# A change to a kernel

A Trainium2 kernel in raw Bass. Each change is traced through the code before it is run; then its result is given, and at the end why.

## The inputs

From the reference program:

~~~python
kernel_name = 'mk_pixart_resid_d1_seqx_r8_62c9c3'
~~~

The reference program's inputs, by name, type and shape:

~~~text
x: float32 [16, 128, 128]
ctx_1024: float32 [16, 128, 128]
cond_1024: float32 [16, 128]
L0_xcond_fusion_W: float32 [128, 256]
L0_xcond_fusion_b: float32 [128]
L0_xcond_ln_gamma: float32 [128]
L0_xcond_ln_beta: float32 [128]
L0_ffn_gate_w: float32 [128, 8]
L0_ffn_w1: float32 [8, 128, 512]
L0_ffn_w2: float32 [8, 512, 128]
~~~

## The kernel

This version passes the check below. Parts that the changes do not touch are left out, as marked.

~~~python
from contextlib import ExitStack
import concourse.bass as bass
from concourse import mybir
ALU = mybir.AluOpType
ACT = mybir.ActivationFunctionType
F32 = mybir.dt.float32
F32R = mybir.dt.float32r
BF16 = mybir.dt.bfloat16
U32 = mybir.dt.uint32
AX_X = mybir.AxisListType.X
P = 128
B = 16
H = 128
CH = 4
TPC = B // CH
N = TPC * P
L = 4
E = 8
F = 512
FC = F // P
UNITS = 2 * CH
NB = 3
BLK = 40
DUMMY = BLK - 2 * B
REG = B * P + P
RW = H + 2
DEST, WGT = H, H + 1
Q = 8
LN_EPS = 1e-5
CLAMP_LO = 1e-8
CLAMP_HI = 1.0 - 1e-8
def after(engine, semaphore, count):
    if not (isinstance(count, int) and count <= 0):
        engine.wait_ge(semaphore, count)
def program(nc, x, ctx_w, cond, fusion_w, fusion_b, ln_gamma, ln_beta, gate_w, w1, w2, out, rows, yrows):
    with ExitStack() as stack:
        def sb(name, shape, dt=F32):
            return stack.enter_context(nc.sbuf_tensor(name, shape, dt))
        def sem(name):
            return stack.enter_context(nc.semaphore(name))
        banks = [stack.enter_context(nc.psum_tensor(f"bank{i}", [P, 512], F32)) for i in range(8)]
        pU, pC, pR = banks[0:2], banks[2:4], banks[6:8]
        pV, pX = banks[4], banks[5]
        post_bank = [pX, pU[0], pX, pU[1]]
        xt = sb("x_tokens", [P, B, H])
        x2 = sb("x2", [P, B, H])
        x0 = x2
        x0T = sb("x_normed_T", [P, CH * N])
        ident = sb("ident", [P, P])
        cmat = sb("centering", [P, P])
        before = sb("tokens_before", [P, P], BF16)
# ... lines 52 to 67 left out
        fwt_raw = sb("fwt_raw", [P, 2, H])
        fwt_g = sb("fwt_g", [P, 2, H])
        fb_row = sb("fb_row", [1, H])
        fbias = sb("fbias", [P, H])
        gw = sb("gate_w", [P, E])
        wst = sb("w_stage", [P, 2, F])
        w1s = sb("w1_split", [P, E, 2, F], F32R)
        w2s = sb("w2_split", [P, E, FC, 2, P], F32R)
        stats = sb("stats", [P, B, 6])
        mv = sb("mv", [P, B, 2])
        vpe = sb("vpe", [P, B])
        rs0 = sb("rs0", [P, B])
        mhalf = sb("minus_half", [P, TPC])
        warm = sb("table_warm_up", [P, 1])
        T1 = sb("tanh_u", [P, NB, N])
        T2 = sb("tanh_mhalf_u", [P, NB, N])
        Ab = sb("decay", [P, NB, N])
        Bb = sb("drive", [P, NB, N])
        R = sb("resid", [P, NB, N])
        CS = sb("cent", [P, NB, N])
        SQ = sb("sq", [P, NB, N])
        ve = sb("var_eps", [P, NB, TPC])
        rs = sb("rstd", [P, NB, TPC])
        n = sb("n", [P, 2, CH * N])
        yall = n[:].rearrange("p d (c t) -> p (d c t)", c=CH).rearrange("p (c t k h) -> p c t k h", c=CH, t=TPC, k=2)
        xr = sb("routed_rows", [P, 2, B, RW])
        pad = sb("pad_rows", [P, E + DUMMY, RW])
        top8 = sb("sorted_logits", [P, TPC, E])
# ... lines 96 to 105 left out
        M = sb("chosen", [P, B, E], BF16)
# ... lines 107 to 128 left out
        yb = T2[:, 0:2, :].rearrange("p t (q h) -> p (t q) h", q=Q // 2)
        s_ldw, s_ldc, s_ldf, s_ldg = (sem(s) for s in ("w_loaded", "cols_loaded", "fusion_loaded", "gate_loaded"))
        s_ldx = [sem(f"x_loaded{c}") for c in range(CH)]
        s_lde = [sem(f"experts_loaded{c}") for c in range(2)]
        s_high, s_split, s_padw = sem("weights_high"), sem("weights_split"), sem("pads_written")
        s_const, s_dve, s_pool = sem("constants_ready"), sem("vector_step"), sem("pool_step")
        s_st, s_x0, s_xt, s_tr = sem("stats0"), sem("x0_normed"), sem("x0T_ready"), sem("transposed")
        s_prep, s_wt, s_rs0 = sem("prep_products"), sem("prep_copied"), sem("rstd0_ready")
        s_u, s_t, s_b, s_a, s_a0 = sem("u"), sem("t"), sem("b"), sem("a"), sem("a0")
        s_clip, s_s, s_r, s_c, s_cs, s_sq = sem("clipped"), sem("s"), sem("r"), sem("c"), sem("cs"), sem("sq")
        s_v, s_ve, s_p, s_rb, s_n = sem("v"), sem("ve"), sem("p"), sem("rb"), sem("n_ready")
        s_f, s_x2, s_st2, s_xn, s_tr2, s_xt2, s_xr = (sem(v) for v in
            ("fused", "x2_ready", "stats2", "xn", "tr2", "xt2", "xr"))
        s_lg, s_gap, s_exp, s_m, s_pos, s_slot = (sem(v) for v in ("lg", "gap", "exp", "m", "pos", "slots"))
        s_weights, s_msum = sem("weights_ready"), sem("chunk_counted")
        s_pads, s_scat, s_cnt, s_tab = sem("pads_stored"), sem("scattered"), sem("counted"), sem("table_ready")
        s_xb = [sem(f"xb{q}") for q in range(Q)]
        s_sc = [sem(f"y_scattered{q}") for q in range(Q)]
        s_xtr, s_xh, s_xl, s_up, s_g, s_gtr, s_gh, s_gl, s_dn, s_y, s_meta = (sem(v) for v in
            ("xtr", "xh", "xl", "up", "g_ready", "gtr", "gh", "gl", "down", "y", "meta"))
        s_ylow = sem("y_low_ready")
        s_yl = [sem(f"yl{c}") for c in range(CH)]
        s_sum, s_fin, s_out = sem("sum"), sem("fin"), sem("stored")
        block = stack.enter_context(nc.Block())
        K = UNITS * L
        STEPS = K + 9
        def pidx(k):
            l, j = k // UNITS, k % UNITS
            return j // 2 if l == 0 else CH + UNITS * (l - 1) + j
        def unit_of(p):
            return 2 * p + 1 if p < CH else p + CH
        def projects(k):
            return k < K and (k >= UNITS or k % 2 == 0)
        def projected_in(s):
            return s + 1 if 0 < s < UNITS - 1 else s
        def staged(i):
            return wst[:, i % 2].rearrange("p (f c) -> p f c", f=FC)
        def split_part(i, part):
            return w1s[:, i // 2, part].rearrange("p (f c) -> p f c", f=FC) if i % 2 == 0 else w2s[:, i // 2, :, part]
        def block_steps(engine, step):
            for s in range(Q):
                step(s, s)
            with engine.Fori(1, BLK // Q) as i:
                for u in range(Q):
                    step(i * Q + u, u)
            for s in range(BLK, BLK + 3):
                step(s, s % Q)
        def has(s, d):
            return not isinstance(s, int) or 0 <= s - d < BLK
        @block.sync
        def _(sp):
            xv = x.rearrange("b s d -> s b d")
            sp.dma_start(xt[:, 0:TPC, :], xv[:, 0:TPC, :]).then_inc(s_ldx[0], 16)
            sp.dma_start(w_raw[:], ctx_w[0:L].rearrange("l h i -> h l i")).then_inc(s_ldw, 16)
            for c in range(1, CH):
                sp.dma_start(xt[:, c * TPC:(c + 1) * TPC, :], xv[:, c * TPC:(c + 1) * TPC, :]).then_inc(s_ldx[c], 16)
            for i in range(2 * E):
                after(sp, s_split, i - 1)
# ... lines 187 to 202 left out
            def load(j, q):
                after(sp, s_meta, j - Q + 1)
                at = sp.value_load(brow[0:1, bass.ds(j, 1)], min_val=0, max_val=E * REG + (DUMMY - 1) * P)
                sp.dma_start(xb[:, q, :], rows[bass.ds(at, P), :]).then_inc(s_xb[q], 16)
# ... lines 207 to 216 left out
            for c in range(CH):
                sp.wait_ge(s_fin, c + 1)
                sp.dma_start(out.rearrange("b s d -> s b d")[:, c * TPC:(c + 1) * TPC, :],
                             x2[:, c * TPC:(c + 1) * TPC, :]).then_inc(s_out, 16)
            sp.wait_ge(s_out, 16 * CH)
        @block.scalar
        def _(act):
# ... lines 224 to 231 left out
            def copy_x0T(c):
                act.wait_ge(s_tr, c + 1)
                nc.scalar.copy(x0T[:, c * N:(c + 1) * N], pR[c % 2][:]).then_inc(s_xt, 1)
            def tanhs(k):
                l, p = k // UNITS, pidx(k)
                act.wait_ge(s_u, p + 1)
                if p >= NB:
                    act.wait_ge(s_b, p - NB + 1)
                    act.wait_ge(s_a0, unit_of(p - NB) + 1)
                if p == 0:
                    act.wait_ge(s_wt, 3)
                if p == CH:
                    act.wait_ge(s_wt, 5)
                q = p % NB
                nc.scalar.activation(T1[:, q], pU[p % 2][:], ACT.Tanh, bias=b_full[:, l:l + 1]).then_inc(s_t, 1)
                nc.scalar.activation(T2[:, q], pU[p % 2][:], ACT.Tanh, bias=b_half[:, l:l + 1], scale=-0.5).then_inc(s_t, 1)
            def centre(k):
                l = k // UNITS
                act.wait_ge(s_c, k + 1)
                after(act, s_n, k - NB + 1)
                after(act, s_v, k - NB + 1)
                q = k % NB
                nc.scalar.activation(SQ[:, q], pC[k % 2][:], ACT.Square, bias=cb[:, l:l + 1]).then_inc(s_sq, 1)
                nc.scalar.activation(CS[:, q], pC[k % 2][:], ACT.Identity, bias=cb[:, l:l + 1]).then_inc(s_cs, 1)
            def split_high(i):
                act.wait_ge(s_lde[i % 2], 16 * (i // 2 + 1))
                nc.scalar.activation(split_part(i, 0), staged(i), ACT.Copy).then_inc(s_high, 1)
            def post_transposed(c):
                act.wait_ge(s_xn, c + 1)
                tiles = slice(c * TPC, (c + 1) * TPC)
                nc.scalar.copy(xr[:, 1, tiles, 0:H], xr[:, 0, tiles, 0:H]).then_inc(s_xr, 1)
                act.wait_ge(s_tr2, c + 1)
                nc.scalar.copy(x0T[:, c * N:(c + 1) * N], post_bank[c][:]).then_inc(s_xt2, 1)
            def post_exp(c):
                act.wait_ge(s_gap, c + 1)
                after(act, s_weights, c)
                nc.scalar.activation(ratio[:], gap[:], ACT.Exp).then_inc(s_exp, 1)
            act.wait_ge(s_prep, 2)
            nc.scalar.copy(wt_raw[:], pX[:]).then_inc(s_wt, 1)
            copy_x0T(0)
            act.wait_ge(s_pool, 5)
            for s in range(STEPS):
                if 1 <= s < CH:
                    copy_x0T(s)
                if projects(projected_in(s)):
                    tanhs(projected_in(s))
                if 0 <= s - 2 < K:
                    centre(s - 2)
                if 6 <= s < 6 + 2 * E:
                    split_high(s - 6)
                for c in range(CH):
                    if s == 31 + 2 * c:
                        post_transposed(c)
                    if s == 32 + 2 * c:
                        post_exp(c)
            act.wait_ge(s_tab, 1)
            for e in range(1, E, 2):
                at = act.value_load(prow[0:1, e:e + 1], min_val=0, max_val=E * REG)
                act.dma_start(rows[bass.ds(at, P), :], pad[:, e, :]).then_inc(s_pads, 16)
            def step(s, u):
                if has(s, 0):
                    act.wait_ge(s_xtr, s + 1)
# ... lines 294 to 312 left out
        def _(pool):
            nc.gpsimd.memset(ident[:], 0.0).then_inc(s_pool, 1)
            nc.gpsimd.memset(mhalf[:], -0.5).then_inc(s_pool, 1)
            nc.gpsimd.memset(inv_h[:], 1.0 / H).then_inc(s_pool, 1)
            nc.gpsimd.memset(ones_row[:], 1.0).then_inc(s_pool, 1)
            nc.gpsimd.memset(cb[:], 0.0).then_inc(s_pool, 1)
            pool.wait_ge(s_pool, 5)
            nc.gpsimd.affine_select(out=ident[:], in_=ident[:], compare_op=ALU.not_equal, fill=1.0, base=0,
                                    pattern=[[-1, P]], channel_multiplier=1).then_inc(s_const, 1)
            def power0(c, count, counted):
                pool.wait_ge(counted, count)
                nc.gpsimd.tensor_tensor(rs0[:, c * TPC:(c + 1) * TPC], vpe[:, c * TPC:(c + 1) * TPC],
                                        mhalf[:], ALU.pow).then_inc(s_rs0, 1)
            for c in range(CH - 1):
                power0(c, c + 1, s_st)
            def routing_constants():
                nc.gpsimd.memset(ones_bf[:], 1.0).then_inc(s_pool, 1)
                nc.gpsimd.memset(ones8[:], 1.0).then_inc(s_pool, 1)
                nc.gpsimd.memset(pad[:], 0.0).then_inc(s_pool, 1)
                pool.wait_ge(s_pool, 8)
                nc.gpsimd.affine_select(out=before[:], in_=ones_bf[:], compare_op=ALU.is_gt, fill=0.0, base=0,
                                        pattern=[[1, P]], channel_multiplier=-1).then_inc(s_const, 1)
                loose = dict(allow_small_or_imprecise_dtypes=True)
                nc.gpsimd.iota(rank[:], pattern=[[0, 2], [0, TPC], [-1, E]], base=E, channel_multiplier=0, **loose).then_inc(s_const, 1)
                nc.gpsimd.iota(eoff[:], pattern=[[0, TPC], [REG, E]], base=0, channel_multiplier=0, **loose).then_inc(s_const, 1)
                nc.gpsimd.iota(c128[:], pattern=[[0, E], [P, B]], base=0, channel_multiplier=0, **loose).then_inc(s_const, 1)
                nc.gpsimd.iota(jj[:], pattern=[[1, BLK], [0, E]], base=0, channel_multiplier=0, **loose).then_inc(s_const, 1)
                for k in range(2):
                    nc.gpsimd.iota(xr[:, k, :, DEST].bitcast(U32), pattern=[[2 * P, B]], base=k, channel_multiplier=2
                                   ).then_inc(s_const, 1)
                nc.gpsimd.iota(pad[:, :, DEST].bitcast(U32), pattern=[[P, E + DUMMY]], base=2 * B * P, channel_multiplier=1
                               ).then_inc(s_padw, 1)
            def decay(k):
                p = pidx(k)
                pool.wait_ge(s_t, 2 * p + 2)
                after(pool, s_r, k - NB + 1)
                nc.gpsimd.tensor_scalar(Ab[:, k % NB], T2[:, p % NB], 0.5, 0.5, ALU.mult, ALU.add).then_inc(s_a0, 1)
            def power(k):
                pool.wait_ge(s_ve, k + 1)
                after(pool, s_rb, k - NB + 1)
                nc.gpsimd.tensor_tensor(rs[:, k % NB], ve[:, k % NB], mhalf[:], ALU.pow).then_inc(s_p, 1)
            def split(i):
                pool.wait_ge(s_high, i + 1)
                nc.gpsimd.tensor_tensor(split_part(i, 1), staged(i), split_part(i, 0).bitcast(F32), ALU.subtract
                                        ).then_inc(s_split, 1)
            def scatter(c, k):
                if k == 0:
                    pool.wait_ge(s_slot, c + 1)
                    pool.wait_ge(s_weights, c + 1)
                else:
                    pool.wait_ge(s_xr, c + 1)
                for t in range(TPC):
                    nc.gpsimd.indirect_dma_start(rows[:], bass.IndirectOffsetOnAxis(slot[:, c, k, t:t + 1], 0),
                                                 xr[:, k, c * TPC + t, :], None).then_inc(s_scat, 16)
            for s in range(STEPS):
                if s < K:
                    decay(s)
                if s == 0:
                    power0(CH - 1, CH, s_st)
                if s == 23:
                    routing_constants()
                if 0 <= s - 3 < K:
                    power(s - 3)
                if 6 <= s < 6 + 2 * E:
                    split(s - 6)
                for c in range(CH):
                    if s == 30 + 2 * c:
                        power0(c, c + 1, s_st2)
                    for k in range(2):
                        if s == 33 + 2 * c + k:
                            scatter(c, k)
            for j in range(BLK):
                q = j % Q
                pool.wait_ge(s_y, j + 1)
                nc.gpsimd.indirect_dma_start(yrows[:], bass.IndirectOffsetOnAxis(meta[:, q, 0:1].bitcast(U32), 0),
                                             yb[:, q, :], None).then_inc(s_sc[q], 16)
        @block.vector
        def _(dve):
            steps = [0]
            def done(ins):
                steps[0] += 1
                ins.then_inc(s_dve, 1)
            def link(ins):
                done(ins)
                dve.wait_ge(s_dve, steps[0])
            def layernorm(src, c):
                for t in range(c * TPC, (c + 1) * TPC):
                    done(nc.vector.bn_stats(stats[:, t], src[:, t]))
                dve.wait_ge(s_dve, steps[0])
                for t in range(c * TPC, (c + 1) * TPC):
                    done(nc.vector.bn_aggr(mv[:, t], stats[:, t]))
                dve.wait_ge(s_dve, steps[0])
                return nc.vector.tensor_scalar(vpe[:, c * TPC:(c + 1) * TPC], mv[:, c * TPC:(c + 1) * TPC, 1], LN_EPS,
                                               None, ALU.add)
            def normed(dst, src, c, count):
                dve.wait_ge(s_rs0, count)
                for t in range(c * TPC, (c + 1) * TPC):
                    ins = nc.vector.tensor_scalar(dst(t), src[:, t], mv[:, t, 0:1], rs0[:, t:t + 1],
                                                  ALU.subtract, ALU.mult)
                return ins
            def drive(k):
                p = pidx(k)
                dve.wait_ge(s_t, 2 * p + 2)
                q = p % NB
                nc.vector.scalar_tensor_tensor(out=Bb[:, q], in0=T2[:, q], scalar=-1.0, in1=T1[:, q],
                                               op0=ALU.add, op1=ALU.mult).then_inc(s_b, 1)
            def clip(k):
                q = k % NB
                dve.wait_ge(s_a0, k + 1)
                nc.vector.tensor_scalar(Ab[:, q], Ab[:, q], CLAMP_LO, CLAMP_HI, ALU.max, ALU.min).then_inc(s_clip, 1)
            def reset(k):
                dve.wait_ge(s_clip, k + 1)
                q = k % NB
                first = 0 if k % 2 == 0 else P - 1
                nc.vector.memset(Ab[:, q, first::P], 0.0).then_inc(s_a, 1)
            def scan(k):
                l, j, p = k // UNITS, k % UNITS, pidx(k)
# ... lines 430 to 432 left out
                q, d, c = k % NB, j % 2, j // 2
                way = slice(None) if d == 0 else slice(None, None, -1)
                a_, b_, o_ = (v[:, way] for v in (Ab[:, q], Bb[:, p % NB], R[:, q]))
                ins = nc.vector.tensor_tensor_scan(out=o_, data0=a_, data1=b_, initial=0.0, op0=ALU.mult, op1=ALU.add)
                if l == 0:
                    ins.then_inc(s_r, 1)
                else:
                    ins.then_inc(s_s, 1)
            def residual(k):
                j = k % UNITS
                q, d, c = k % NB, j % 2, j // 2
                dve.wait_ge(s_s, k - UNITS + 1)
                nc.vector.scalar_tensor_tensor(out=R[:, q], in0=n[:, d, c * N:(c + 1) * N], scalar=gam2[:],
                                               in1=R[:, q], op0=ALU.mult, op1=ALU.add).then_inc(s_r, 1)
            def addeps(k):
                dve.wait_ge(s_v, k + 1)
                after(dve, s_p, k - NB + 1)
                nc.vector.tensor_scalar(ve[:, k % NB], pV[:, 0:TPC], 4 * LN_EPS, None, ALU.add).then_inc(s_ve, 1)
            def norm(k):
                j = k % UNITS
                q, d, c = k % NB, j % 2, j // 2
                dve.wait_ge(s_rb, k + 1)
                dve.wait_ge(s_cs, k + 1)
                nc.vector.tensor_tensor(n[:, d, c * N:(c + 1) * N], CS[:, q], pR[k % 2][:], ALU.mult).then_inc(s_n, 1)
            def post_x2(c):
                tiles = slice(c * TPC, (c + 1) * TPC)
                dve.wait_ge(s_f, c + 1)
                nc.vector.tensor_tensor(x2[:, tiles], xt[:, tiles], post_bank[c][:].rearrange("p (t h) -> p t h", t=TPC),
                                        ALU.add).then_inc(s_x2, 1)
                dve.wait_ge(s_x2, c + 1)
                layernorm(x2, c).then_inc(s_st2, 1)
            def post_route(c):
                tiles = slice(c * TPC, (c + 1) * TPC)
                dve.wait_ge(s_lg, c + 1)
                lg = post_bank[c][:, 0:TPC * E].rearrange("p (t e) -> p t e", e=E)
                for t in range(TPC):
                    done(nc.vector.max(top8[:, t], lg[:, t]))
                dve.wait_ge(s_dve, steps[0])
                nc.vector.tensor_tensor(gap[:], top8[:, :, 1], top8[:, :, 0], ALU.subtract).then_inc(s_gap, 1)
                for k in range(2):
                    ins = nc.vector.tensor_tensor(tied[:, k], lg, top8[:, :, k:k + 1].to_broadcast([P, TPC, E]), ALU.is_equal)
                    done(ins)
                dve.wait_ge(s_dve, steps[0])
                link(nc.vector.tensor_tensor(tied[:], tied[:], rank[:], ALU.mult))
                for k in range(2):
                    if k == 1:
                        link(nc.vector.scalar_tensor_tensor(out=tied[:, 1], in0=oh[:, 0], scalar=0.0, in1=tied[:, 1],
                                                            op0=ALU.is_equal, op1=ALU.mult))
                    link(nc.vector.tensor_reduce(best[:, k], tied[:, k], AX_X, ALU.max))
                    link(nc.vector.tensor_tensor(oh[:, k], tied[:, k], best[:, k].unsqueeze(2).to_broadcast([P, TPC, E]),
                                                 ALU.is_equal))
                nc.vector.tensor_tensor(M[:, tiles], oh[:, 0], oh[:, 1], ALU.add).then_inc(s_m, 1)
                dve.wait_ge(s_exp, c + 1)
                link(nc.vector.tensor_scalar(total[:], ratio[:], 1.0, None, ALU.add))
                link(nc.vector.reciprocal(xr[:, 0, tiles, WGT], total[:]))
                nc.vector.tensor_tensor(xr[:, 1, tiles, WGT], ratio[:], xr[:, 0, tiles, WGT], ALU.mult).then_inc(s_weights, 1)
                dve.wait_ge(s_m, c + 1)
                with nc.allow_low_precision(reason="sums of four ones"):
                    nc.vector.tensor_reduce(Msum[:, c], M[:, tiles].rearrange("p t e -> p e t"), AX_X, ALU.add
                                            ).then_inc(s_msum, 1)
            def post_slots(c):
                dve.wait_ge(s_pos, c + 1)
                pos = post_bank[c][:, 0:TPC * E].rearrange("p (t e) -> p t e", e=E)
                link(nc.vector.tensor_tensor(place[:], pos, eoff[:], ALU.add))
                link(nc.vector.tensor_tensor(picked[:], oh[:], place[:].unsqueeze(1).to_broadcast([P, 2, TPC, E]), ALU.mult))
                with nc.allow_low_precision(reason="whole numbers, one of them other than zero"):
                    nc.vector.tensor_reduce(slot[:, c], picked[:], AX_X, ALU.add).then_inc(s_slot, 1)
            def stats0(c):
                dve.wait_ge(s_ldx[c], 16)
                layernorm(xt, c).then_inc(s_st, 1)
            def normed0(c):
                normed(lambda t: x0[:, t], xt, c, c + 1).then_inc(s_x0, 1)
            stats0(0)
            dve.wait_ge(s_ldc, 48)
            dve.wait_ge(s_const, 1)
            done(nc.vector.tensor_scalar(ngam[:], gam[:], -1.0, None, ALU.mult))
            done(nc.vector.tensor_scalar(gam2[:], gam[:], 2.0, None, ALU.mult))
            nc.vector.tensor_scalar(cmat[:], ident[:], -1.0 / H, None, ALU.add).then_inc(s_wt, 1)
            normed0(0)
            dve.wait_ge(s_prep, 1)
            link(nc.vector.tensor_copy(b_full[:, 0:1], pV[:, 0:1]))
            done(nc.vector.tensor_copy(b_raw[:], pV[:, 0:L]))
            nc.vector.tensor_scalar(b_half[:, 0:1], b_full[:, 0:1], -0.5, None, ALU.mult).then_inc(s_wt, 1)
            stats0(1)
            stats0(2)
            normed0(1)
            stats0(3)
            normed0(2)
            for s in range(STEPS):
                if 0 <= s - 1 < K:
                    clip(s - 1)
                    if projects(s - 1):
                        drive(s - 1)
                    reset(s - 1)
                    scan(s - 1)
                if 0 <= s - 3 < K:
                    addeps(s - 3)
                if UNITS <= s - 1 < K:
                    residual(s - 1)
                if 0 <= s - 4 < K:
                    norm(s - 4)
                if s == 4:
                    dve.wait_ge(s_wt, 3)
                    link(nc.vector.tensor_scalar(wt_g[:], wt_raw[:], ngam[:], None, ALU.mult))
                if s == 1:
                    normed0(3)
                if s == 2:
                    dve.wait_ge(s_prep, 3)
                    link(nc.vector.tensor_copy(fwt_raw[:], pX[:, 0:2 * H].rearrange("p (d o) -> p d o", d=2)))
                    nc.vector.tensor_scalar(fwt_g[:], fwt_raw[:], ngam[:], None, ALU.mult).then_inc(s_wt, 1)
                if s == 5:
                    dve.wait_ge(s_prep, 4)
                    done(nc.vector.tensor_scalar(cb[:, 1:L], pX[:, L:L + 1].to_broadcast([P, L - 1]), -2.0, None, ALU.mult))
                    link(nc.vector.tensor_tensor(b_full[:, 1:L], pX[:, 1:L], b_raw[:, 1:L], ALU.add))
                    nc.vector.tensor_scalar(b_half[:, 1:L], b_full[:, 1:L], -0.5, None, ALU.mult).then_inc(s_wt, 1)
                if s == 6:
                    dve.wait_ge(s_prep, 5)
                    link(nc.vector.tensor_copy(fbias[:], pX[:, 0:H]))
                if 7 <= s < 7 + CH:
                    tiles = slice((s - 7) * TPC, (s - 6) * TPC)
                    done(nc.vector.tensor_tensor(xt[:, tiles], xt[:, tiles],
                                                 fbias[:].unsqueeze(1).to_broadcast([P, TPC, H]), ALU.add))
                if s == 30:
                    dve.wait_ge(s_const, 8)
                for c in range(CH):
                    if s == 30 + 2 * c:
                        post_x2(c)
                    if s == 31 + 2 * c:
                        normed(lambda t: xr[:, 0, t, 0:H], x2, c, CH + c + 1).then_inc(s_xn, 1)
                    if s == 32 + 2 * c:
                        post_route(c)
                    if s == 33 + 2 * c:
                        post_slots(c)
            dve.wait_ge(s_cnt, 1)
            link(nc.vector.tensor_copy(cnt[:], post_bank[0][0:1, 0:E]))
            nc.vector.tensor_tensor(prow[:], cnt[:], eoff[0:1, 0], ALU.add).then_inc(s_tab, 1)
            link(nc.vector.tensor_tensor(gtc[:], cnt[:].unsqueeze(2).to_broadcast([1, E, B]), c128[:], ALU.is_gt))
            link(nc.vector.tensor_reduce(nblk[:], gtc[:], AX_X, ALU.add))
            done(nc.vector.tensor_scalar(dlt[:], nblk[:], -float(P), float(REG), ALU.mult, ALU.add))
            link(nc.vector.tensor_tensor_scan(out=endb[:], data0=ones8[:], data1=nblk[:], initial=0.0,
                                              op0=ALU.mult, op1=ALU.add))
            link(nc.vector.tensor_tensor(ge[:], jj[:], endb[:].unsqueeze(1).to_broadcast([1, BLK, E]), ALU.is_ge))
            link(nc.vector.tensor_reduce(tj[:], ge[:], AX_X, ALU.add))
            done(nc.vector.tensor_scalar(eid[:], tj[:], float(E - 1), None, ALU.min))
            link(nc.vector.tensor_tensor(ge[:], ge[:], dlt[:].unsqueeze(1).to_broadcast([1, BLK, E]), ALU.mult))
            link(nc.vector.tensor_reduce(tr_[:], ge[:], AX_X, ALU.add))
            nc.vector.scalar_tensor_tensor(out=brow[:], in0=jj[:, :, 0], scalar=float(P), in1=tr_[:],
                                           op0=ALU.mult, op1=ALU.add).then_inc(s_tab, 1)
            def step(s, u):
                if has(s, 0):
# ... lines 583 to 592 left out
                if has(s, 3):
                    q = (u - 3) % Q
                    dve.wait_ge(s_ylow, s - 2)
                    nc.vector.scalar_tensor_tensor(out=yb[:, q], in0=banks[6 + (u - 3) % 2][:, 0:H],
                                                   scalar=meta[:, q, 1:2], in1=yl[:, (u - 3) % 2],
                                                   op0=ALU.mult, op1=ALU.add).then_inc(s_y, 1)
            block_steps(dve, step)
            for c in range(CH):
                tiles = slice(c * TPC, (c + 1) * TPC)
                dve.wait_ge(s_yl[c], 16)
                nc.vector.tensor_tensor(x2[:, tiles], x2[:, tiles], yall[:, c, :, 0], ALU.add).then_inc(s_sum, 1)
                dve.wait_ge(s_sum, c + 1)
                nc.vector.tensor_tensor(x2[:, tiles], x2[:, tiles], yall[:, c, :, 1], ALU.add).then_inc(s_fin, 1)
        @block.tensor
        def _(pe):
            mm, tr = nc.tensor.matmul, nc.tensor.transpose
            def transpose_x0(c):
                pe.wait_ge(s_x0, c + 1)
                after(pe, s_xt, c - 1)
                for t in range(TPC):
                    ins = tr(pR[c % 2][:, t * P:(t + 1) * P], x0[:, c * TPC + t, :], ident[:])
                ins.then_inc(s_tr, 1)
            pe.wait_ge(s_const, 1)
            pe.wait_ge(s_ldc, 48)
            mm(pV[:, 0:L], b_rows[:], ident[0:L, 0:L], start=True, stop=True).then_inc(s_prep, 1)
            pe.wait_ge(s_ldw, 16)
            for l in range(L):
                ins = tr(pX[:, l * H:(l + 1) * H], w_raw[:, l, :], ident[:])
            ins.then_inc(s_prep, 1)
            transpose_x0(0)
            def project(k):
                l, j, p = k // UNITS, k % UNITS, pidx(k)
                d, c = j % 2, j // 2
                if l == 0:
                    pe.wait_ge(s_xt, c + 1)
                    src, wt = x0T[:, c * N:(c + 1) * N], wt_raw
                else:
                    pe.wait_ge(s_n, k - UNITS + 1)
                    src, wt = n[:, d, c * N:(c + 1) * N], wt_g
                after(pe, s_t, 2 * (p - 1))
                if k == 0:
                    pe.wait_ge(s_wt, 3)
                mm(pU[p % 2][:], wt[:, l * H:(l + 1) * H], src, start=True, stop=True).then_inc(s_u, 1)
            def centre(k):
                pe.wait_ge(s_r, k + 1)
                after(pe, s_cs, k - 1)
                mm(pC[k % 2][:], cmat[:], R[:, k % NB], start=True, stop=True).then_inc(s_c, 1)
            def variance(k):
                pe.wait_ge(s_sq, k + 1)
                after(pe, s_ve, k)
                for t in range(TPC):
                    ins = mm(pV[:, t:t + 1], SQ[:, k % NB, t * P:(t + 1) * P], inv_h[:], start=True, stop=True)
                ins.then_inc(s_v, 1)
            def spread(k):
                pe.wait_ge(s_p, k + 1)
                after(pe, s_n, k - 1)
                if k == 0:
                    pe.wait_ge(s_xt, CH)
                for t in range(TPC):
                    ins = mm(pR[k % 2][:, t * P:(t + 1) * P], rs[:, k % NB, t:t + 1].to_broadcast([P, P]), ident[:],
                             start=True, stop=True)
                ins.then_inc(s_rb, 1)
            def fuse(c):
                pe.wait_ge(s_n, 3 * UNITS + 2 * c + 2)
                if c == 0:
                    pe.wait_ge(s_prep, 5)
                if c % 2:
                    pe.wait_ge(s_t, 2 * (K - CH))
                if c == 2:
                    pe.wait_ge(s_slot, 1)
                for t in range(TPC):
                    for d in range(2):
                        ins = mm(post_bank[c][:, t * H:(t + 1) * H], n[:, d, (c * TPC + t) * P:(c * TPC + t + 1) * P],
                                 fwt_g[:, d, :], start=(d == 0), stop=(d == 1))
                ins.then_inc(s_f, 1)
            def post_transpose(c):
                pe.wait_ge(s_xn, c + 1)
                for t in range(TPC):
                    ins = tr(post_bank[c][:, t * P:(t + 1) * P], xr[:, 0, c * TPC + t, 0:H], ident[:])
                ins.then_inc(s_tr2, 1)
            def post_logits(c):
                pe.wait_ge(s_ldg, 16)
                pe.wait_ge(s_xt2, c + 1)
                for t in range(TPC):
                    ins = mm(post_bank[c][:, t * E:(t + 1) * E], x0T[:, (c * TPC + t) * P:(c * TPC + t + 1) * P], gw[:],
                             start=True, stop=True)
                ins.then_inc(s_lg, 1)
            def post_positions(c):
                pe.wait_ge(s_const, 2)
                pe.wait_ge(s_m, c + 1)
                tiles = slice(c * TPC, (c + 1) * TPC)
                mm(post_bank[c][:, 0:TPC * E], before[:], M[:, tiles].rearrange("p t e -> p (t e)"), start=True, stop=False)
                for t in range(TPC - 1):
                    ins = mm(post_bank[c][:, (t + 1) * E:TPC * E], ones_bf[:],
                             M[:, c * TPC + t:c * TPC + t + 1].to_broadcast([P, TPC - 1 - t, E]),
                             start=False, stop=(c == 0 and t == TPC - 2))
                after(pe, s_msum, c)
                for b in range(c):
                    ins = mm(post_bank[c][:, 0:TPC * E], ones_bf[:], Msum[:, b:b + 1].to_broadcast([P, TPC, E]),
                             start=False, stop=(b == c - 1))
                ins.then_inc(s_pos, 1)
            for s in range(STEPS):
                if projects(projected_in(s)):
                    project(projected_in(s))
                if 0 <= s - 2 < K:
                    centre(s - 2)
                if 0 <= s - 3 < K:
                    variance(s - 3)
                if 0 <= s - 4 < K:
                    spread(s - 4)
                if 0 <= s < CH - 1:
                    transpose_x0(s + 1)
                if s == 1:
                    pe.wait_ge(s_ldf, 32)
                    for d in range(2):
                        ins = tr(pX[:, d * H:(d + 1) * H], fw_raw[:, d, :], ident[:])
                    ins.then_inc(s_prep, 1)
                if s == 4:
                    pe.wait_ge(s_wt, 4)
                    for l in range(1, L):
                        mm(pX[:, l:l + 1], wt_raw[:, l * H:(l + 1) * H], bet[:], start=True, stop=True)
                    mm(pX[:, L:L + 1], cmat[:], bet[:], start=True, stop=True).then_inc(s_prep, 1)
                if s == 6:
                    pe.wait_ge(s_wt, 5)
                    for d in range(2):
                        mm(pX[:, 0:H], bet[:].to_broadcast([P, P]), fwt_raw[:, d, :], start=(d == 0), stop=False)
                    mm(pX[:, 0:H], ones_row[:], fb_row[:], start=False, stop=True).then_inc(s_prep, 1)
                for c in range(CH):
                    if s == 30 + 2 * c:
                        fuse(c)
                    if s == 31 + 2 * c:
                        post_transpose(c)
                    if s == 32 + 2 * c:
                        post_logits(c)
                    if s == 33 + 2 * c:
                        post_positions(c)
            pe.wait_ge(s_slot, 3)
            for c in range(CH):
                pe.wait_ge(s_msum, c + 1)
                ins = mm(post_bank[0][:, 0:E], ones_bf[:], Msum[:, c], start=(c == 0), stop=(c == CH - 1))
            ins.then_inc(s_cnt, 1)
            pe.wait_ge(s_split, 2 * E)
            pe.wait_ge(s_tab, 2)
            pe.wait_ge(s_slot, 4)
            experts = {}
            def expert(s, u, d):
                if d == 1 or u < 2:
                    experts[(u - d) % Q] = pe.value_load(eid[0:1, bass.ds(s - d, 1)], min_val=0, max_val=E - 1)
                return experts[(u - d) % Q]
            def step(s, u):
                if has(s, 1):
                    e = expert(s, u, 1)
                if has(s, 0):
                    q = u % Q
                    pe.wait_ge(s_xb[q], (16 // Q) * (s - q) + 16)
                    tr(banks[q % 2][:, 0:P], xb[:, q, 0:H], ident[:]).then_inc(s_xtr, 1)
                if has(s, 1):
                    q = (u - 1) % 2
                    pe.wait_ge(s_xl, s)
                    mm(banks[2 + q][:], xh[:, q], w1s[:, :, 0][:, bass.ds(e, 1)], start=True, stop=False)
                    mm(banks[2 + q][:], xh[:, q], w1s[:, :, 1][:, bass.ds(e, 1)], start=False, stop=False)
                    mm(banks[2 + q][:], xl[:, q], w1s[:, :, 0][:, bass.ds(e, 1)], start=False, stop=True).then_inc(s_up, 1)
                if has(s, 3):
                    e = expert(s, u, 3)
# ... lines 757 to 774 left out
_INS = ["x", "ctx_1024", "cond_1024", "L0_xcond_fusion_W", "L0_xcond_fusion_b", "L0_xcond_ln_gamma", "L0_xcond_ln_beta",
        "L0_ffn_gate_w", "L0_ffn_w1", "L0_ffn_w2"]
def kernel(**inputs):
# ... lines 778 to 782 left out
    for name in _INS:
        a = np.ascontiguousarray(inputs[name])
        arrays[f"in_{name}"] = a
        args.append(nc.dram_tensor(f"in_{name}", a.shape, mybir.dt.from_np(a.dtype), kind="ExternalInput").ap())
    args.append(nc.dram_tensor("out", (B, P, H), F32, kind="ExternalOutput").ap())
    args.append(nc.dram_tensor("rows", (E * REG + DUMMY * P, RW), F32).ap())
    args.append(nc.dram_tensor("yrows", ((2 * B + E + DUMMY) * P, H), F32).ap())
# ... lines 790 to 792 left out
~~~

## The check

Each version is built for the chip and then run in the instruction-level simulator with its race detector on. The run must end, and the outputs must be finite and agree with the reference within bounds. A version can fail by a data race, a semaphore race, a deadlock, NaN or inf, wrong values, a read of memory that it has not written, or a refusal by the build. The simulator fills memory that was never written with NaN and refuses most reads of bytes that still belong to an earlier tile. The race detector takes semaphore waits and drains, with what follows from them, as order. Queue order serves between TensorE's matmuls and transposes, except in the row-tile case below; on another engine it does not order a compute instruction's write after an earlier compute instruction's read, whatever the distance. It also counts as data races, when nothing orders them, two engines on one PSUM bank and 32-partition quadrant, reads included; two matmuls from different row tiles of one tiling mode into one bank and quadrant; and two Pool instructions in which different Q7 cores both read or both write the same 16 partitions, the cores being counted from each operand's start partition. A wait on an engine's compute instruction covers its earlier compute instructions. Most reads of SBUF or PSUM bytes last written under another tensor's name are refused, padding included.

## Change 1, to the kernel above

~~~diff
--- before.py
+++ after.py
@@ -77,6 +77,8 @@
         mv = sb("mv", [P, B, 2])
         vpe = sb("vpe", [P, B])
         rs0 = sb("rs0", [P, B])
+        negmu = sb("neg_mean", [P, CH, TPC])
+        nm = sb("scaled_mean", [P, CH, TPC])
         mhalf = sb("minus_half", [P, TPC])
         warm = sb("table_warm_up", [P, 1])
         T1 = sb("tanh_u", [P, NB, N])
@@ -140,7 +142,8 @@
         s_f, s_x2, s_st2, s_xn, s_tr2, s_xt2, s_xr = (sem(v) for v in
             ("fused", "x2_ready", "stats2", "xn", "tr2", "xt2", "xr"))
         s_lg, s_gap, s_exp, s_m, s_pos, s_slot = (sem(v) for v in ("lg", "gap", "exp", "m", "pos", "slots"))
-        s_weights, s_msum = sem("weights_ready"), sem("chunk_counted")
+        s_weights, s_msum, s_biased, s_nm = (sem(v) for v in ("weights_ready", "chunk_counted", "x_biased", "scaled_mean"))
+        s_negmu = sem("neg_mean")
         s_pads, s_scat, s_cnt, s_tab = sem("pads_stored"), sem("scattered"), sem("counted"), sem("table_ready")
         s_xb = [sem(f"xb{q}") for q in range(Q)]
         s_sc = [sem(f"y_scattered{q}") for q in range(Q)]
@@ -256,10 +259,21 @@
             def split_high(i):
                 act.wait_ge(s_lde[i % 2], 16 * (i // 2 + 1))
                 nc.scalar.activation(split_part(i, 0), staged(i), ACT.Copy).then_inc(s_high, 1)
+            def post_x2(c):
+                act.wait_ge(s_f, c + 1)
+                nc.scalar.copy(x2[:, c * TPC:(c + 1) * TPC], post_bank[c][:].rearrange("p (t h) -> p t h", t=TPC)
+                               ).then_inc(s_x2, 1)
+            def post_normed(c):
+                tiles = slice(c * TPC, (c + 1) * TPC)
+                act.wait_ge(s_nm, c + 1)
+                act.wait_ge(s_x2, c + 1)
+                for t in range(TPC):
+                    ins = nc.scalar.activation(xr[:, 0, c * TPC + t, 0:H], x2[:, c * TPC + t], ACT.Identity,
+                                               bias=nm[:, c, t:t + 1], scale=rs0[:, c * TPC + t:c * TPC + t + 1])
+                ins.then_inc(s_xn, 1)
+                act.wait_ge(s_xn, c + 1)
+                nc.scalar.copy(xr[:, 1, tiles, 0:H], xr[:, 0, tiles, 0:H]).then_inc(s_xr, 1)
             def post_transposed(c):
-                act.wait_ge(s_xn, c + 1)
-                tiles = slice(c * TPC, (c + 1) * TPC)
-                nc.scalar.copy(xr[:, 1, tiles, 0:H], xr[:, 0, tiles, 0:H]).then_inc(s_xr, 1)
                 act.wait_ge(s_tr2, c + 1)
                 nc.scalar.copy(x0T[:, c * N:(c + 1) * N], post_bank[c][:]).then_inc(s_xt2, 1)
             def post_exp(c):
@@ -273,6 +287,9 @@
             for s in range(STEPS):
                 if 1 <= s < CH:
                     copy_x0T(s)
+                for c in range(CH):
+                    if s == 32 + 2 * c:
+                        post_transposed(c)
                 if projects(projected_in(s)):
                     tanhs(projected_in(s))
                 if 0 <= s - 2 < K:
@@ -280,8 +297,10 @@
                 if 6 <= s < 6 + 2 * E:
                     split_high(s - 6)
                 for c in range(CH):
+                    if s == 30 + 2 * c:
+                        post_x2(c)
                     if s == 31 + 2 * c:
-                        post_transposed(c)
+                        post_normed(c)
                     if s == 32 + 2 * c:
                         post_exp(c)
             act.wait_ge(s_tab, 1)
@@ -373,11 +392,16 @@
                     routing_constants()
                 if 0 <= s - 3 < K:
                     power(s - 3)
+                for c in range(CH):
+                    if s == 31 + 2 * c:
+                        power0(c, c + 1, s_st2)
+                        pool.wait_ge(s_negmu, c + 1)
+                        pool.wait_ge(s_rs0, CH + c + 1)
+                        nc.gpsimd.tensor_tensor(nm[:, c], negmu[:, c], rs0[:, c * TPC:(c + 1) * TPC], ALU.mult
+                                                ).then_inc(s_nm, 1)
                 if 6 <= s < 6 + 2 * E:
                     split(s - 6)
                 for c in range(CH):
-                    if s == 30 + 2 * c:
-                        power0(c, c + 1, s_st2)
                     for k in range(2):
                         if s == 33 + 2 * c + k:
                             scatter(c, k)
@@ -454,13 +478,11 @@
                 dve.wait_ge(s_rb, k + 1)
                 dve.wait_ge(s_cs, k + 1)
                 nc.vector.tensor_tensor(n[:, d, c * N:(c + 1) * N], CS[:, q], pR[k % 2][:], ALU.mult).then_inc(s_n, 1)
-            def post_x2(c):
-                tiles = slice(c * TPC, (c + 1) * TPC)
-                dve.wait_ge(s_f, c + 1)
-                nc.vector.tensor_tensor(x2[:, tiles], xt[:, tiles], post_bank[c][:].rearrange("p (t h) -> p t h", t=TPC),
-                                        ALU.add).then_inc(s_x2, 1)
+            def post_stats(c):
                 dve.wait_ge(s_x2, c + 1)
                 layernorm(x2, c).then_inc(s_st2, 1)
+                nc.vector.tensor_scalar(negmu[:, c], mv[:, c * TPC:(c + 1) * TPC, 0], -1.0, None, ALU.mult
+                                        ).then_inc(s_negmu, 1)
             def post_route(c):
                 tiles = slice(c * TPC, (c + 1) * TPC)
                 dve.wait_ge(s_lg, c + 1)
@@ -519,6 +541,9 @@
             stats0(3)
             normed0(2)
             for s in range(STEPS):
+                for c in range(CH):
+                    if s == 33 + 2 * c:
+                        post_slots(c)
                 if 0 <= s - 1 < K:
                     clip(s - 1)
                     if projects(s - 1):
@@ -550,19 +575,15 @@
                     link(nc.vector.tensor_copy(fbias[:], pX[:, 0:H]))
                 if 7 <= s < 7 + CH:
                     tiles = slice((s - 7) * TPC, (s - 6) * TPC)
-                    done(nc.vector.tensor_tensor(xt[:, tiles], xt[:, tiles],
-                                                 fbias[:].unsqueeze(1).to_broadcast([P, TPC, H]), ALU.add))
+                    nc.vector.tensor_tensor(xt[:, tiles], xt[:, tiles],
+                                            fbias[:].unsqueeze(1).to_broadcast([P, TPC, H]), ALU.add).then_inc(s_biased, 1)
                 if s == 30:
                     dve.wait_ge(s_const, 8)
                 for c in range(CH):
-                    if s == 30 + 2 * c:
-                        post_x2(c)
-                    if s == 31 + 2 * c:
-                        normed(lambda t: xr[:, 0, t, 0:H], x2, c, CH + c + 1).then_inc(s_xn, 1)
                     if s == 32 + 2 * c:
                         post_route(c)
-                    if s == 33 + 2 * c:
-                        post_slots(c)
+                    if s == 30 + 2 * c:
+                        post_stats(c)
             dve.wait_ge(s_cnt, 1)
             link(nc.vector.tensor_copy(cnt[:], post_bank[0][0:1, 0:E]))
             nc.vector.tensor_tensor(prow[:], cnt[:], eoff[0:1, 0], ALU.add).then_inc(s_tab, 1)
@@ -655,15 +676,17 @@
             def fuse(c):
                 pe.wait_ge(s_n, 3 * UNITS + 2 * c + 2)
                 if c == 0:
-                    pe.wait_ge(s_prep, 5)
+                    pe.wait_ge(s_biased, CH)
                 if c % 2:
                     pe.wait_ge(s_t, 2 * (K - CH))
                 if c == 2:
                     pe.wait_ge(s_slot, 1)
+                mm(post_bank[c][:], ident[:], xt[:, c * TPC:(c + 1) * TPC].rearrange("p t h -> p (t h)"),
+                   start=True, stop=False)
                 for t in range(TPC):
                     for d in range(2):
                         ins = mm(post_bank[c][:, t * H:(t + 1) * H], n[:, d, (c * TPC + t) * P:(c * TPC + t + 1) * P],
-                                 fwt_g[:, d, :], start=(d == 0), stop=(d == 1))
+                                 fwt_g[:, d, :], start=False, stop=(t == TPC - 1 and d == 1))
                 ins.then_inc(s_f, 1)
             def post_transpose(c):
                 pe.wait_ge(s_xn, c + 1)
@@ -696,6 +719,13 @@
                     project(projected_in(s))
                 if 0 <= s - 2 < K:
                     centre(s - 2)
+                for c in range(CH):
+                    if s == 30 + 2 * c:
+                        fuse(c)
+                    if s == 32 + 2 * c:
+                        post_logits(c)
+                    if s == 33 + 2 * c:
+                        post_positions(c)
                 if 0 <= s - 3 < K:
                     variance(s - 3)
                 if 0 <= s - 4 < K:
@@ -718,14 +748,8 @@
                         mm(pX[:, 0:H], bet[:].to_broadcast([P, P]), fwt_raw[:, d, :], start=(d == 0), stop=False)
                     mm(pX[:, 0:H], ones_row[:], fb_row[:], start=False, stop=True).then_inc(s_prep, 1)
                 for c in range(CH):
-                    if s == 30 + 2 * c:
-                        fuse(c)
                     if s == 31 + 2 * c:
                         post_transpose(c)
-                    if s == 32 + 2 * c:
-                        post_logits(c)
-                    if s == 33 + 2 * c:
-                        post_positions(c)
             pe.wait_ge(s_slot, 3)
             for c in range(CH):
                 pe.wait_ge(s_msum, c + 1)
~~~

### Trace

1. Hunks in order.
- New SBUF `negmu`, `nm`, [P,4,4]; new semaphores `s_biased`, `s_nm`, `s_negmu`.
- ACT gains `post_x2` (copy `post_bank[c]` to `x2`, `s_x2`) and `post_normed` (writes `xr[:,0]`, `xr[:,1]`; `s_xn`, `s_xr`); `post_transposed` keeps only the `x0T` copy.
- ACT loop: `post_transposed` first in step 32+2c, `post_x2` at 30+2c, `post_normed` at 31+2c.
- Pool: second `power0` moves to 31+2c after `power(s-3)`, then `nm`.
- DVE: `post_x2` becomes `post_stats` with `negmu`; `post_slots` goes first in its step; the bias add increments `s_biased`; the second `normed` is removed.
- PE: `fuse` waits on `s_biased` and seeds the bank with `ident @ xt`; `fuse`, `post_logits`, `post_positions` move before `variance` and `spread`.

2. Constants: K=32, STEPS=41, CH-K gives `s_t >= 56` in odd `fuse`. `post_bank` = pX, pU[0], pX, pU[1]. In step s, `norm(s-4)` brings `s_n` to s-3. `fuse(c)` at s=30+2c waits `s_n >= 26+2c`, that is `norm(25+2c)`, DVE step s-1. `norm(k)` needs `spread(k)` from PE step k+4 = s-1, which precedes `fuse` in the PE queue. No cycle there.

3. Queues at the tail, looking for a cycle.
- Step 30. PE: project 30, centre 28, `fuse(0)`, variance 27, spread 26. ACT: tanhs 30, centre 28, `post_x2(0)` (needs `s_f` 1). DVE ends with `post_stats(0)` (needs `s_x2` 1). PE centre 28 needs `s_r >= 29`, residual 28 at DVE step 29. All met.
- Step 31. Pool: decay 31, power 28, `power0(0)` (needs `s_st2` 1, DVE step 30), `nm(0)`. Power 28 needs `addeps(28)` at DVE step 31, which needs variance 28, which needs ACT centre 28. ACT: tanhs 31, centre 29, `post_normed(0)` (needs `s_nm`). DVE step 31 first needs decay 30 and tanhs 30, both earlier. PE ends with `post_transpose(0)`. Met.
- Step 32. PE: centre 30 (residual 30, DVE step 31), c=0 `post_logits(0)`, c=1 `fuse(1)`. ACT begins with `post_transposed(0)`, needing `s_tr2` 1 from PE step 31, so logits proceed. `fuse(1)` needs `norm(27)` at step 31. ACT: centre 30, `post_exp(0)` (needs `s_gap` 1), then `post_x2(1)`. DVE step 32: clip/scan 31, addeps 29 (variance 29, after `fuse(1)`), norm 28, `post_route(0)`, `post_stats(1)`. `s_gap` is raised in `post_route(0)` before its `s_exp` wait. Met.
- Step 33. DVE begins with `post_slots(0)`, needing `s_pos` 1. PE: centre 31, `post_positions(0)` needing `s_m` 1 from step 32. ACT centre 31, `post_normed(1)`. Pool: power 30 (addeps 30, after slots), `nm(1)`, `scatter(0,0)`. Met.
- Step 34. PE: `post_logits(1)`, `fuse(2)` needing `s_slot` 1 and `s_n >= 30` (norm 29, step 33); variance 31, spread 30. Met. Step 36: `fuse(3)` needs `s_n >= 32`, norm 31 at step 35. Steps 35 to 40 repeat the same pattern.
No cycle in the printed lines.

4. Bank use by `fuse(0)`. The last earlier reader of pX is the DVE copy into `fbias` at s=6. The bias adds follow its `link`, and `s_biased >= 4` covers them. The same wait orders the PE read of `xt` after its write, for every c, since the wait sits in the PE stream before later fuses. `fwt_g` is covered by `s_wt >= 4`. Closed.

5. `fuse(1)` on pU[0], `fuse(3)` on pU[1]: the last p is pidx(31)=4+16+7=27, `s_t` ends at 56, the wait covers every tanh. `fuse(2)` on pX: the readers were ACT `post_x2(0)`, `post_transposed(0)`, DVE route and slots; `s_slot >= 1` follows from all through `s_pos`, `s_m`, `s_lg`, `s_xt2`. Ordered.

6. Is `post_transpose(c)` ordered after the ACT read of the bank in `post_x2(c)`? It waits `s_xn >= c+1`, an ACT instruction later than that copy, and a wait covers earlier instructions. `post_logits` waits `s_xt2`; route waits `s_lg`; positions waits `s_m`, after the last `lg` read. No two engines meet on the bank.

7. Accumulation. The seed matmul writes 512 fp32 columns on 128 partitions with `start=True`: one bank, bits cleared then set on all columns. The eight following matmuls add. `ident.T @ xt` gives `xt` with tokens on partitions, matching the [token, h] layout of the fusion products. The Trainium skill's page "PSUM — Partial Sum Buffer" names an identity matmul with the first flag as the safe way to seed; no second start falls inside the group, as `fuse` is contiguous. The view `p t h -> p (t h)` of a slice of `xt` is contiguous.

8. ACT write of `x2`, which is also `x0`. Earlier accesses: DVE `normed0` writes, PE `transpose_x0` reads. The transposes precede `fuse` on PE, and `s_f` covers them; they waited on `s_x0`. Closed. The final DVE sums on `x2` must follow ACT's `post_normed` reads: `s_xn`, `s_tr2`, `s_xt2`, `s_lg`, which DVE waits on in `post_route(c)`.

9. `negmu` reads `mv[..., 0]` after `dve.wait_ge(s_dve, steps[0])` on `bn_aggr`. Each chunk has its own slice, written once before Pool's `s_negmu` wait. The stride-2 read has the form of the `vpe` read. Removing four `done` calls lowers `steps[0]` and the increments alike.

10. `rs0` rewrite by the second `power0(c)`. Earlier readers are DVE `normed0(c)`, covered by `s_st2`, a later DVE instruction. `s_rs0` counts 4 from the first pass, then CH+c+1 = 5..8; the Pool self-wait orders `nm` after the write. ACT reads `rs0` and `nm` after `s_nm >= c+1`, which covers both. All Pool operands start at partition 0. `vpe` rewrite: Pool's first read is covered by the `s_rs0` wait in `normed0(c)`.

11. Value: Identity gives `rs0*x + (-mean*rs0)`, equal to `(x-mean)*rs0` up to fp32 rounding. The page "ScalarE: Activation LUTs" allows [128,1] pointer scale and bias; both are fp32 SBUF columns.

12. Waits lost with removed blocks. `s_f` moved to ACT; `s_rs0` replaced by `s_nm`. The DVE `s_const >= 8` wait formerly came before the `xr` write, but iota touches only column DEST; ACT writes 0:H, disjoint bytes. The `xr[:,1]` copy follows `act.wait_ge(s_xn, c+1)`. DVE writes `xr[..., WGT]`, also disjoint. `scatter(c,0)` waits `s_slot`, which follows `s_xn` through the PE chain.

13. `x0T` rewrite in `post_transposed`: readers were layer-0 projects and other chunks' logits; `s_tr2` covers earlier PE instructions. `oh`, `place`, `picked`: `post_slots(c)` at 33+2c precedes `post_route(c+1)` at 34+2c, whose write of `oh` follows links on later DVE instructions. `best` and `tied` likewise. `gap` rewrite: `post_route(c)` waited `s_exp`.

14. Moved `variance`/`spread` keep their own waits on pV and pR. Each new semaphore has one incrementing engine. Growth is 128 bytes per partition and three semaphores; the total cannot be formed. Parts of `scan`, `step` and `kernel` are left out and are not judged.

15. No fault was found in the printed lines. The riskiest new accesses are the seed matmul into pX, closed by `pe.wait_ge(s_biased, CH)` and `pe.wait_ge(s_slot, 1)`, and ACT's read of `rs0`, closed by `act.wait_ge(s_nm, c + 1)`. The version is expected to pass.

Verdict before the run: it passes the check (chance of passing: 82 in 100).

### Result

The version passed the check.

## Why change 1 passed

A near version failed with a data race:

~~~text
PsumBankConflict: PSUM bank conflict (core 0): DVE READ(bank5) and the earlier Activation READ(bank5) both use PSUM bank 5, partitions 0-31, and nothing orders them: the earlier instruction is Activation instruction #141 and engine DVE is only synchronized with Activation instructions through #135.
Prior Instruction I-795 : ACT TensorCopy wait:S[fused]>=1 out=[dt.float32@x2_set:[[2048, 128], [1, 512]]] in=[dt.float32@bank5_set:[[512, 128], [1, 512]]]  update:S[x2_ready]++1
Current Instruction I-2296 : DVE BNStats wait:S[fused]>=1 out=[dt.float32@stats_set:[[96, 128], [1, 6]]] in=[dt.float32@bank5_set:[[512, 128], [1, 128]]]  update:S[vector_step]++1
~~~

From that version to this one:

~~~diff
--- before.py
+++ after.py
@@ -420,7 +420,7 @@
                 done(ins)
                 dve.wait_ge(s_dve, steps[0])
-            def layernorm(src, c, first):
+            def layernorm(src, c):
                 for t in range(c * TPC, (c + 1) * TPC):
-                    done(nc.vector.bn_stats(stats[:, t], src[:, first + t - c * TPC]))
+                    done(nc.vector.bn_stats(stats[:, t], src[:, t]))
                 dve.wait_ge(s_dve, steps[0])
                 for t in range(c * TPC, (c + 1) * TPC):
@@ -480,6 +480,6 @@
                 nc.vector.tensor_tensor(n[:, d, c * N:(c + 1) * N], CS[:, q], pR[k % 2][:], ALU.mult).then_inc(s_n, 1)
             def post_stats(c):
-                dve.wait_ge(s_f, c + 1)
-                layernorm(post_bank[c][:].rearrange("p (t h) -> p t h", t=TPC), c, 0).then_inc(s_st2, 1)
+                dve.wait_ge(s_x2, c + 1)
+                layernorm(x2, c).then_inc(s_st2, 1)
                 nc.vector.tensor_scalar(negmu[:, c], mv[:, c * TPC:(c + 1) * TPC, 0], -1.0, None, ALU.mult
                                         ).then_inc(s_negmu, 1)
@@ -522,5 +522,5 @@
             def stats0(c):
                 dve.wait_ge(s_ldx[c], 16)
-                layernorm(xt, c, c * TPC).then_inc(s_st, 1)
+                layernorm(xt, c).then_inc(s_st, 1)
             def normed0(c):
                 normed(lambda t: x0[:, t], xt, c, c + 1).then_inc(s_x0, 1)
~~~

The weak spot is `post_bank[c]` just after `fuse(c)`, because the change hands its evacuation to ACT while DVE still needs the statistics. ACT's `post_x2` waits on `s_f` and is the only reader of the bank at that point. DVE's `post_stats` waits with `dve.wait_ge(s_x2, c + 1)` and runs `layernorm(x2, c)` on the SBUF copy.

The near version had `dve.wait_ge(s_f, c + 1)` and ran `layernorm` on `post_bank[c]` itself. Both readers were released by the same increment. The message shows this: I-795 (ACT copy into `x2`) and I-2296 (DVE BNStats) both carry `wait:S[fused]>=1` and read `bank5`, which is `pX`, `post_bank[0]`.

The deciding rule is in the message: two engines on one bank and quadrant need an order, even when both only read. The Trainium skill's page "PSUM — Partial Sum Buffer" agrees, and reports a collision error and wrong data for a ScalarE read against a VectorE read. In the original kernel DVE alone read the bank between `s_f` and the transposes that overwrite it.

DVE's next read of the bank, in `post_route`, follows ACT's copies through `s_lg`, `s_xt2`, `s_tr2` and `s_xn`. Behaviour on the chip: not run.

The trace in hindsight. Steps 3 to 7 decided it: no cycle of waits, each use of `post_bank[c]` ordered, one `start=True` per `fuse`. One slip in step 2: "CH-K gives `s_t >= 56`"; the code has `2 * (K - CH)` = 56, while CH-K is -28. The 56 used in step 5 is right.

Step 3 recorded that `post_stats(0)` needs `s_x2`, but step 6 concluded that no two engines meet on the bank without naming DVE's statistics, and step 15 named other accesses as riskiest. Step 14 left the space total and parts of `scan`, `step` and `kernel` unjudged; the pass settles these for the build and simulator.

To carry over. When a PSUM evacuation moves to another engine, list every engine that reads that bank after the producer's semaphore. Two readers released by the same increment are unordered, so check that the second waits on the first, or, as here, waits for the SBUF copy and reads that instead of the bank.
